# A change to a kernel

A Trainium2 kernel in raw Bass. Each change is traced through the code before it is run; then its result is given, and at the end why.

## The inputs

From the reference program:

~~~python
kernel_name = 'mk_adaln_d2_jaxref_r8_8990a8'
~~~

The reference program's inputs, by name, type and shape:

~~~text
L0_attn_hidden_states: float32 [4, 1024, 128]
L0_attn_Wq: float32 [128, 1024]
L0_attn_Wk: float32 [128, 256]
L0_attn_Wv: float32 [128, 256]
L0_attn_Wo: float32 [1024, 128]
L0_ffn_gate_w: float32 [8, 128]
L0_ffn_w1: float32 [8, 128, 352]
L0_ffn_w2: float32 [8, 176, 128]
L0_c: float32 [4, 128]
L0_wmod: float32 [128, 768]
L1_attn_W_in: float32 [128, 256]
L1_attn_conv_w: float32 [128, 1, 4]
L1_attn_conv_b: float32 [128]
L1_attn_W_xproj: float32 [128, 33]
L1_attn_log_A: float32 [128, 16]
L1_attn_D_param: float32 [128]
L1_attn_W_out: float32 [128, 128]
L1_ffn_router_w: float32 [128, 8]
L1_ffn_w1: float32 [8, 128, 512]
L1_ffn_w2: float32 [8, 512, 128]
L1_ffn_bias: float32 [1, 1, 128]
L1_c: float32 [4, 128]
L1_wmod: float32 [128, 768]
~~~

## The kernel

This version passes the check below. Parts that the changes do not touch are left out, as marked.

~~~python
from contextlib import ExitStack
import numpy as np
import concourse.bass as bass
from concourse import mybir
F32 = mybir.dt.float32
F32R = mybir.dt.float32r
I32 = mybir.dt.int32
BF16 = mybir.dt.bfloat16
ALU = mybir.AluOpType
ACT = mybir.ActivationFunctionType
AX = mybir.AxisListType.X
P = 128
BATCH, SEQ, HID = 4, 1024, 128
TOK = BATCH * SEQ
TILES = TOK // P
TPB = SEQ // P
BANK = 512
# ... lines 18 to 28 left out
        self.sem = on.sem if on else ctx.enter_context(nc.semaphore(name))
        self.step, self.n, self.at = step, on.n if on else 0, {}
    def add(self, key):
        self.n += self.step
        self.at[key] = self.n
class Steps:
    def __init__(self, nc, ctx, name):
        self.sem = ctx.enter_context(nc.semaphore(name))
# ... lines 37 to 40 left out
class Modulation:
    ROOM = 2 * BATCH + 6 * HID + 2 * BATCH * HID
    COLS, GATES = 3, 11
    def __init__(self, nc, ctx, sems, banks, layer, c_t, wmod, mod_t, gate_bc, rows_bc=None, room=None):
        if room is None:
            room = ctx.enter_context(nc.sbuf_tensor(f"mod{layer}", [P, self.ROOM], F32))
        at = 2 * BATCH
        self.ct, self.sct = room[:, 0:BATCH], room[:, BATCH:at]
        self.wm = room[:, at:at + 6 * HID]
        at += 6 * HID
        self.sign, self.size = (room[:, at + i * BATCH * HID:at + (i + 1) * BATCH * HID].rearrange("p (b n) -> p b n", b=BATCH)
                                for i in range(2))
        self.c_t, self.wmod, self.mod_t, self.gate_bc, self.rows_bc = c_t, wmod, mod_t, gate_bc, rows_bc
        self.ps_col = banks[0][:, 0:6 * BATCH].rearrange("p (j b) -> p j b", b=BATCH)
        self.ps_row = [bank.rearrange("p (b n) -> p b n", b=BATCH) for bank in banks[1:3]]
# ... lines 56 to 74 left out
    def tensor_rows(self, e):
        for w, j in enumerate((2, 5)):
            for b in range(BATCH):
# ... lines 78 to 80 left out
        if self.rows_bc is not None:
            e.wait_ge(self.done.sem, self.GATES)
            for w, j in enumerate((3, 4)):
                for b in range(BATCH):
# ... lines 85 to 114 left out
def row_stats(e, x, stats, mv, tiles, c):
    for i in tiles:
        st = e.bn_stats(stats[:, i, :], x[:, i, :])
    st.then_inc(c.sem, c.up())
    e.wait_ge(c.sem, c.n)
    for i in tiles:
        st = e.bn_aggr(mv[:, i, :], stats[:, i, :])
    st.then_inc(c.sem, c.up())
# ... lines 123 to 126 left out
class Norm:
# ... lines 128 to 165 left out
    def scalar(self, e):
        e.activation(self.std[:, :], self.mv[:, :, 1], ACT.Sqrt, bias=self.eps[:, 0:1]).then_inc(self.had_std.sem, 1)
        for n in range(TILES // 4):
            if not self.on_act(n):
                continue
            b, cols = n * 4 // TPB, slice(n * BANK, (n + 1) * BANK)
# ... lines 172 to 177 left out
    def vector(self, e):
# ... lines 179 to 182 left out
        for i in range(TILES):
# ... lines 184 to 186 left out
            if i % 4 == 3 and not self.on_act(n):
                b, cols = i // TPB, slice(n * BANK, (n + 1) * BANK)
# ... lines 189 to 220 left out
class Split:
# ... lines 222 to 226 left out
    def scalar(self, e):
        for c in range(self.n):
            cc = slice(c * self.width, (c + 1) * self.width)
            e.wait_ge(*self.had(c))
            e.activation(self.hi[:, cc], self.src[:, cc], ACT.Copy).then_inc(self.hi_done, 1)
    def gpsimd(self, e):
        for c in range(self.n):
            cc = slice(c * self.width, (c + 1) * self.width)
            e.wait_ge(self.hi_done, c + 1)
            e.tensor_tensor(self.lo[:, cc], self.src[:, cc], self.hi[:, cc].bitcast(F32), ALU.subtract).then_inc(self.lo_done, 1)
# ... lines 237 to 246 left out
def load_attention(e, a, tensors, x, early, late):
# ... lines 248 to 255 left out
    e.dma_start(x[:, TPB:TILES, :], a["x"][1:BATCH].rearrange("b (t p) n -> p (b t) n", p=P)).then_inc(late, 16)
# ... lines 257 to 265 left out
GROUPS = BATCH * HKV
# ... lines 267 to 339 left out
    for at, step in list(order):
# ... lines 341 to 346 left out
    return sorted(order, key=lambda item: item[0])
def attention(nc, sems, a, h_t, attn_t, wo, ident, eps, zeros, stats, mv, mod_t, gates, slots_in, slots_zero):
# ... lines 349 to 351 left out
    with ExitStack() as ctx:
# ... lines 353 to 356 left out
        def mark(name, step=1):
            return Mark(nc, sems, name, step)
# ... lines 359 to 383 left out
        x_stats, x_std, x_norm, x_turn, x_out = (mark(n) for n in ("x_stats", "x_std", "x_norm", "x_turn", "x_out"))
        for key in ("bn", "aggr", "rstd", "nmr"):
# ... lines 386 to 393 left out
        proj, v_pe, s1_pe, s2_pe, pv_pe, sum_pe, rows_pe, wo_pe = (
            mark(n) for n in ("proj_pe", "v_pe", "s1_pe", "s2_pe", "pv_pe", "sum_pe", "rows_pe", "wo_pe"))
        turned, k_lo, q_lo, s1_max, o_norm, wo_scale = (
            mark(n) for n in ("rot_dve", "k_lo", "q_lo", "s1_max", "o_norm", "wo_scale"))
        row_chain = Steps(nc, sems, "attn_stats")
        rotated, added, causal, summed = mark("rot_pool"), mark("wo_add"), mark("causal"), mark("acc_pool")
        v_copy, hi_act, shift_act, s2_exp, log_l, inv_act = (
            mark(n) for n in ("v_copy", "hi_act", "shift_act", "s2_exp", "log_l", "inv_l"))
        q_in = [{r: mark(f"q_in{i}{r}", 16) for r in range(ROTS) if r % (1 + NPAIR)} for i in range(2)]
        rows_in = [[mark(f"x2_rows{i}{c}", 16) for c in range(NCH)] for i in range(2)]
        x_again = mark("x_again", 16)
# ... lines 405 to 410 left out
        bank, before, had, held = {}, {}, [None] * NBANK, [0.0] * NBANK
        had[0:TPB // 4] = [("turn", 0, n) for n in range(TPB // 4)]
        for at, step in timed:
# ... lines 414 to 508 left out
        def row_of(i):
            return slice(i, i + 1)
# ... lines 511 to 519 left out
        def tensor(e):
# ... lines 521 to 527 left out
            for step in plan:
# ... lines 529 to 534 left out
                elif kind == "rot":
# ... lines 536 to 539 left out
                    cols = slice(g // HKV * SEQ + c * BANK, g // HKV * SEQ + (c + 1) * BANK)
# ... lines 541 to 548 left out
                elif kind == "s1":
                    g, h, qb = key
                    n, qs, c = (qb + 1) * P, slice(qb * P, (qb + 1) * P), qb // QPC
# ... lines 552 to 565 left out
                elif kind == "s2":
                    g, qb, kb = key
                    c = qb // QPC
                    qs, ks = slice(qb * P, (qb + 1) * P), slice(kb * P, (kb + 1) * P)
# ... lines 570 to 618 left out
        def vector(e):
# ... lines 620 to 625 left out
            for i in range(TPB):
                st = e.bn_stats(stats[:, i, :], x[:, i, :])
            st.then_inc(x_stats.sem, 1)
            e.wait_ge(x_stats.sem, x_stats.at[0, "bn"])
            for i in range(TPB):
                st = e.bn_aggr(mv[:, i, :], stats[:, i, :])
            st.then_inc(x_stats.sem, 1)
            mod.vector_cols(e)
            scales(e, 0, slice(0, TPB))
# ... lines 635 to 639 left out
            for step in plan:
# ... lines 641 to 643 left out
                elif kind == "xstat":
# ... lines 645 to 647 left out
                    st = e.bn_stats(stats[:, i, :], x[:, i, :])
                    if i == TILES - 1:
                        st.then_inc(x_stats.sem, 1)
                elif kind == "xscale":
                    e.wait_ge(x_stats.sem, x_stats.at[1, "bn"])
                    for i in range(TPB, TILES):
                        st = e.bn_aggr(mv[:, i, :], stats[:, i, :])
                    st.then_inc(x_stats.sem, 1)
                    scales(e, 1, slice(TPB, TILES))
                elif kind == "rot":
                    g, r = key
                    i, c = rot_order[key], rotation(g, r)[2]
                    cc = slice(c * BANK, (c + 1) * BANK)
# ... lines 661 to 668 left out
                    e.tensor_tensor(rot[i % NROT][:, :], banks(step, BANK), cos[:, cc], ALU.mult)
                    e.stream_shuffle(other[i % NROT][:, :], banks(step, BANK), [k ^ 1 for k in range(32)]).then_inc(turned.sem, 1)
                elif kind == "split":
# ... lines 672 to 674 left out
                    cc = slice(c * BANK, (c + 1) * BANK)
                    e.wait_ge(hi_act.sem, hi_act.at[key])
                    if pair is None:
                        if g >= 3:
                            e.wait_ge(*scores_done(g - 3, NCH - 1))
                        e.scalar_tensor_tensor(k2[g % 3][0:D, cc], rot[i][0:D, :], -float(D) ** -0.5, k1[g % 3][0:D, cc].bitcast(F32),
# ... lines 681 to 713 left out
        def columns(e, b, n, of):
            e.wait_ge(x_turn.sem, x_turn.at[b, n])
            cols = slice(b * SEQ + n * BANK, b * SEQ + (n + 1) * BANK)
# ... lines 717 to 780 left out
        def gpsimd(e):
            e.memset(zeros[:, :, :], 0.0).then_inc(by_pool, 1)
            e.wait_ge(by_pool, 1)
            for step in plan:
                kind, key = step[0], step[1:]
                if kind == "rot":
# ... lines 787 to 789 left out
                    cc = slice(c * BANK, (c + 1) * BANK)
                    e.wait_ge(turned.sem, turned.at[key])
                    e.tensor_tensor(other[i][:, :], other[i][:, :], sin[:, cc], ALU.mult).then_inc(rotated.sem, 1)
# ... lines 793 to 830 left out
        def sync(e):
# ... lines 832 to 837 left out
            for step in plan:
                kind, key = step[0], step[1:]
                if kind == "split" and key in q_lo.at:
# ... lines 841 to 843 left out
                    cc = slice(c * BANK, (c + 1) * BANK)
# ... lines 845 to 847 left out
                    for odd in range(2):
                        h, rows = 2 * pair + odd, slice(odd * D, (odd + 1) * D)
                        e.dma_start(x1[g % 2][0:D, h, cc].bitcast(F32), other[i][rows, :]).then_inc(q_in[g % 2][r].sem, 16)
                    e.wait_ge(q_lo.sem, q_lo.at[key])
                    for odd in range(2):
                        h, rows = 2 * pair + odd, slice(odd * D, (odd + 1) * D)
                        e.dma_start(x1[g % 2][D:P, h, cc].bitcast(F32), rot[i][rows, :]).then_inc(q_in[g % 2][r].sem, 16)
                    for odd in range(2):
                        h, rows = 2 * pair + odd, slice(odd * D, (odd + 1) * D)
                        e.dma_start(x2[g % 2][0:D, h, cc].bitcast(F32), other[i][rows, :]).then_inc(q_in[g % 2][r].sem, 16)
# ... lines 858 to 882 left out
    return (x_again.sem, x_again.at[BATCH - 1]), [q_in[i][r] for i in range(2) for r in q_in[i]], [
# ... lines 884 to 998 left out
def experts_plan():
    behind = {}
    def put(n, c, *steps):
        behind.setdefault(n * NC + c, []).extend(steps)
# ... lines 1003 to 1021 left out
    for k in range(NCHUNK * NC):
# ... lines 1023 to 1027 left out
        plan += behind.get(k, [])
# ... lines 1029 to 1031 left out
def experts(nc, sems, a, x, x_again, attn_t, wo, stats, mv, mod_t, gates, rows_bc, gate, iota, ident, eps, slots_zero, h_t, later):
# ... lines 1033 to 1036 left out
    with ExitStack() as ctx:
# ... lines 1038 to 1061 left out
        ct, sct, wm = sb("ct", [P, BATCH]), sb("sct", [P, BATCH]), sb("wm", [P, 6 * HID])
        sign, size = (sb(n, [P, BATCH, HID]) for n in ("sign", "size"))
# ... lines 1064 to 1072 left out
        tr_pe, up0_pe, up1_pe, rep_pe, dn_pe, comb_copy, silu_act, both_dve, hid_dve, scale_dve, add_pool = (
            sem(n) for n in ("tr", "up0", "up1", "rep", "dn", "comb_t", "silu", "both", "hid", "scale", "add"))
# ... lines 1075 to 1077 left out
        PARTS = (slice(0, TILES - TPB), slice(TILES - TPB, TILES))
# ... lines 1079 to 1093 left out
        def w_cols(c):
            return slice(c * P, (c + 1) * P)
        def tensor(e):
            for step in plan:
# ... lines 1098 to 1136 left out
                elif kind == "mod":
                    if k == 0:
                        e.wait_ge(mod_in, 32)
                        e.wait_ge(mod_silu, 1)
                        for j in range(6):
                            mm = e.matmul(bank[:, j * BATCH:(j + 1) * BATCH], wm[:, j * HID:(j + 1) * HID], sct[:, :], start=True, stop=True)
                    else:
                        j = (2, 5, 3, 4)[k - 1]
                        for b in range(BATCH):
# ... lines 1146 to 1148 left out
                elif kind == "up":
                    k = step[1]
                    n, c = divmod(k, NC)
                    cols, bank = slice(n * BANK, (n + 1) * BANK), ps_up[k % 2]
# ... lines 1153 to 1183 left out
        def route(e, p):
            c = route_chain
            first, end = PHASES[p]
            ts, shape = slice(4 * first, 4 * end), [P, 4 * (end - first), E0]
# ... lines 1188 to 1214 left out
        def weights(e, p):
            c = route_chain
            first, end = PHASES[p]
            ts, shape = slice(4 * first, 4 * end), [P, 4 * (end - first), E0]
# ... lines 1219 to 1240 left out
        def modulation(e, part):
# ... lines 1242 to 1244 left out
            if part == 0:
                cols = ps_c[i % 2][:, 0:6 * BATCH].rearrange("p (j b) -> p j b", b=BATCH)
# ... lines 1247 to 1251 left out
            row = ps_c[i % 2].rearrange("p (b n) -> p b n", b=BATCH)
# ... lines 1253 to 1263 left out
        def vector(e):
            for step in plan:
# ... lines 1266 to 1271 left out
                elif kind == "scale":
                    n = step[1]
                    e.wait_ge(out_pe, n + 1)
                    e.tensor_tensor(scaled[n][:, :, :], ps_c[turn["out", n] % 2].rearrange("p (j n) -> p j n", n=HID),
                                    gates[0][0][:, BATCH - 1:BATCH, :].to_broadcast([P, 4, HID]), ALU.mult).then_inc(out_scale, 1)
# ... lines 1277 to 1329 left out
        def scalar(e):
            e.wait_ge(zeroed, 2)
            for step in plan:
# ... lines 1333 to 1372 left out
                elif kind == "exp":
                    p = step[1]
                    ts = slice(4 * PHASES[p][0], 4 * PHASES[p][1])
# ... lines 1376 to 1392 left out
        def gpsimd(e):
# ... lines 1394 to 1396 left out
            for step in plan:
# ... lines 1398 to 1415 left out
                elif kind == "ln":
                    n = step[1]
                    cols = slice(n * BANK, (n + 1) * BANK)
# ... lines 1419 to 1425 left out
                elif kind == "scale":
                    n = step[1]
                    late = slice(TILES - TPB + 4 * n, TILES - TPB + 4 * n + 4)
# ... lines 1429 to 1455 left out
FG = P // NST
NG = HID // FG
NC2 = SEQ // BANK
SET = 4
NHC = 2 * SET
NDA, AHEAD, NST_BUF = 5, 3, 4
NX, NW = 5, 2
def group_at(i):
    return i % SET * (NG // SET) + i // SET
def scan_plan():
    def prepare(b):
        steps = [[("norm", b, c), ("turn", b, c)] for c in range(NC2)]
        for c in range(NC2):
# ... lines 1469 to 1471 left out
        steps += [[("rep", b, 0, 0)], [("rep", b, 0, 1), ("delta", b)], [("rep", b, 1, 0), ("delta_b", b)], [("rep", b, 1, 1)]]
        return steps + [[]] * (NG - len(steps))
    plan = []
    for c in range(NC2):
        plan += [("conv", 0, c, j) for j in reversed(range(TAPS))] + [("u", 0, c)]
    plan += [("table", 0), ("raw", 0, 0), ("raw", 0, 1), ("soft", 0), ("rep", 0, 0, 0), ("rep", 0, 0, 1), ("delta", 0), ("delta_b", 0),
             ("rep", 0, 1, 0), ("rep", 0, 1, 1)]
    pend = []
    def summed():
# ... lines 1481 to 1483 left out
        if i == NG - 1:
            plan.append(("y", b))
    for b in range(BATCH):
        ahead = prepare(b + 1) if b + 1 < BATCH else [[]] * NG
        for g in range(NG):
# ... lines 1489 to 1493 left out
            if g == NG - 1 and b + 1 < BATCH:
                plan.append(("b_in", b + 1))
            if b == 0 and g == NG - 3:
                plan += [("z", 0, 0), ("z", 0, 1), ("table", 0)]
            if b and g in (3, 4):
                plan.append(("out", b - 1, g - 3))
            if b and g in (5, 6):
                plan.append(("stats", b - 1, g - 5))
    while pend:
        summed()
    for n in range(TPB // 4):
        plan.append(("out", BATCH - 1, n))
    for n in range(TPB // 4):
        plan.append(("stats", BATCH - 1, n))
    return plan
LATER = 8
def scan_weights(e, a, w_in, weights, loaded):
    w_x, w_out, cw, cb, dp, log_a, fold = weights
    e.dma_start(w_in[:, :], a["w_in"]).then_inc(loaded, 16)
    e.dma_start(w_x[:, :], a["w_xproj"]).then_inc(loaded, 16)
    e.dma_start(w_out[:, :], a["w_out"]).then_inc(loaded, 16)
    e.dma_start(cw[:, :], a["conv_w"]).then_inc(loaded, 16)
    e.dma_start(cb[:, :], a["conv_b"]).then_inc(loaded, 16)
    e.dma_start(dp[:, :], a["d_param"]).then_inc(loaded, 16)
    e.dma_start(log_a[:, :], a["log_a"].rearrange("(c n) g -> n c g", n=NST)).then_inc(loaded, 16)
    e.dma_start(fold[:, :], a["fold"].rearrange("(c n) j -> n c j", n=NST)).then_inc(loaded, 16)
def selective_scan(nc, sems, a, u_mem, w_in, x, h_t, spare, wo, marks, weights, loaded, mod_t, gate_bc, ident, eps, stats, mv):
    plan = scan_plan()
    w_x, w_out, cw, cb, dp, log_a, fold = weights
    with ExitStack() as ctx:
        def sb(n, s=(P, SEQ), dt=F32):
            return ctx.enter_context(nc.sbuf_tensor(f"m_{n}", list(s), dt))
        def pb(n, s):
            return ctx.enter_context(nc.psum_tensor(f"m_{n}", s, F32))
        def mark(n, step=1):
            return Mark(nc, sems, f"m_{n}", step, marks.pop())
        def sem(n):
            return sems.enter_context(nc.semaphore(f"m_{n}"))
        w_b, w_c, w_d = sb("w_b", (P, NST, FG)), sb("w_c", (P, NST, FG)), sb("w_d", (P, P))
        a_neg = sb("a_neg", (P, NG))
        log_var, rstd, nmr = (sb(n, (P, TILES)) for n in ("log_var", "rstd", "nmr"))
        xn = [sb(f"xn{i}", (P, 4, HID)) for i in range(2)]
        z = [sb(f"z{i}") for i in range(2)]
        u = [sb(f"u{i}") for i in range(2)]
        w_tap = sb("w_tap", (P, TAPS, HID))
        raw, soft, delta = sb("raw"), sb("soft"), [sb(f"delta{i}") for i in range(2)]
        x_rep = [sb(f"x_rep{i}") for i in range(NX)]
        brep, crep = sb("brep"), [sb(f"crep{i}") for i in range(2)]
        da, st = [sb(f"da{i}") for i in range(NDA)], [sb(f"st{i}") for i in range(NST_BUF)]
        hc = [spare[:, i * SEQ:(i + 1) * SEQ] for i in range(SET)] + [sb(f"hc{i}") for i in range(SET, NHC)]
        y = wo[:, :, :, :].rearrange("p k j n -> p (k j n)")
        w_gated, diag = sb("w_gated", (P, BATCH, HID)), sb("diag", (P, P))
        ps_y = [pb(f"ps_y{i}", [P, BANK]) for i in range(2)]
        ps_w = [pb(f"ps_w{i}", [P, BANK]) for i in range(NW)]
        ps_b, ps_bu = pb("ps_b", [P, SEQ]), pb("ps_bu", [P, SEQ])
        consts, a_exp, a_ready, rstd_act, nmr_dve, gated_pool, u_out = (
            sem(n) for n in ("const", "a", "a_neg", "rstd", "nmr", "gated", "u_out"))
# ... lines 1551 to 1558 stand in the diff
        row_chain = Steps(nc, sems, "m_stats")
        shared = [step for step in plan if step[0] in ("turn", "z", "raw", "rep", "out") or step[0] == "conv" and step[3] == TAPS - 1]
        turn = {step: i for i, step in enumerate(shared)}
        w_pe.add("taps")
        for step in plan:
            kind, key = step[0], step[1:]
            if step in turn and kind != "conv" or kind == "conv" and key[2] == 0:
                w_pe.add(step)
            if kind in ("u", "z", "raw", "rep", "turn"):
                act.add(step)
            elif kind == "norm":
                x_norm.add(key)
            elif kind == "soft":
                act.add(step), act.add(step), act.add(step)
            elif kind == "delta":
                delta_dve.add(step)
            elif kind == "delta_b":
                (delta_b_pool if key[0] else delta_dve).add(step)
# ... lines 1577 to 1584 stand in the diff
                last_pe.add(key[0])
                for c in range(NC2):
                    for m in (y_act, y_pool) if key[0] < BATCH - 1 else (y_last,):
                        m.add(key + (c,))
            elif kind == "out":
                add_act.add(key)
        def bank_read(step):
            past = shared[turn[step] - NW]
            if past[0] == "out":
                return add_act.sem, add_act.at[past[1:]]
            if past[0] == "conv":
                return act.sem, act.at["u", past[1], past[2]]
            return act.sem, act.at[past]
        def y_made(key):
            m = y_pool if key[0] < BATCH - 1 else y_last
            return m.sem, m.at[key]
        def b_ready(b):
            return (act.sem, act.at["b_in", b]) if b else (delta_dve.sem, delta_dve.at["delta_b", 0])
        def behind(b, g, by):
            n = b * NG + g - by
            return divmod(n, NG) if n >= 0 else None
        def cols(b, c):
            return slice(b * SEQ + c * BANK, b * SEQ + (c + 1) * BANK)
        def tensor(e):
            e.wait_ge(loaded, LATER * 16)
            for j in range(TAPS):
                mm = e.matmul(ps_bu[:, j * HID:(j + 1) * HID], cw[:, j:j + 1].to_broadcast([P, P]), ident[:, :], start=True, stop=True)
            mm.then_inc(w_pe.sem, 1)
            e.wait_ge(consts, 1)
            for step in plan:
                kind, key = step[0], step[1:]
                if step in turn:
                    bank = ps_w[turn[step] % NW]
                    if turn[step] >= NW:
                        e.wait_ge(*bank_read(step))
                if kind == "conv":
                    b, c, j = key
                    back = TAPS - 1 - j
                    skip = back if c == 0 else 0
                    at = b * SEQ + c * BANK - back
                    if b:
                        e.wait_ge(act.sem, act.at["turn", b, c])
                    mm = e.matmul(ps_w[turn["conv", b, c, TAPS - 1] % NW][:, skip:BANK], w_tap[:, j, :], h_t[:, at + skip:at + BANK],
                                  start=j == TAPS - 1, stop=j == 0)
                    if j == 0:
                        mm.then_inc(w_pe.sem, 1)
                elif kind == "turn":
                    e.wait_ge(x_norm.sem, x_norm.at[key])
                    for j in range(4):
                        mm = e.transpose(bank[:, j * P:(j + 1) * P], xn[key[1]][:, j, :], ident[:, :])
                    mm.then_inc(w_pe.sem, 1)
                elif kind == "z":
                    b, c = key
                    e.matmul(bank[:, :], w_in[:, HID:2 * HID], h_t[:, cols(b, c)], start=True, stop=True).then_inc(w_pe.sem, 1)
                elif kind == "raw":
                    b, c = key
                    e.wait_ge(consts, 4)
                    e.wait_ge(act.sem, act.at["u", b, c])
                    e.matmul(bank[:, :], w_d[:, :], u[b % 2][:, c * BANK:(c + 1) * BANK], start=True, stop=True).then_inc(w_pe.sem, 1)
                elif kind == "rep":
                    b, w, c = key
                    e.matmul(bank[:, :], (w_b, w_c)[w][:, :, :], u[b % 2][:, c * BANK:(c + 1) * BANK],
                             start=True, stop=True).then_inc(w_pe.sem, 1)
                elif kind == "out":
                    b, n = key
                    e.wait_ge(gated_pool, 2)
                    e.wait_ge(*y_made(key))
                    for j in range(4):
                        blk = slice((n * 4 + j) * P, (n * 4 + j + 1) * P)
                        e.matmul(bank[:, j * HID:(j + 1) * HID], y[:, blk], w_gated[:, b, :], start=True, stop=False)
                        mm = e.matmul(bank[:, j * HID:(j + 1) * HID], ident[:, :], x[:, b * TPB + n * 4 + j, :], start=False, stop=True)
                    mm.then_inc(w_pe.sem, 1)
                elif kind == "sum":
                    b, g = key
                    w0, tile = P - FG - FG * g, P // SET
                    e.wait_ge(hc_pool.sem, hc_pool.at[b, g * SET + SET - 1])
                    if g == 0 and b:
                        e.wait_ge(y_act.sem, y_act.at[b - 1, NC2 - 1])
                    if g == 1:
                        e.wait_ge(gated_pool, 2)
                        for c in range(NC2):
                            e.matmul(ps_y[c][:, :], diag[:, :], u[b % 2][:, c * BANK:(c + 1) * BANK], start=False, stop=False)
                    for c in range(NC2):
                        for m in range(SET):
                            mm = e.matmul(ps_y[c][m * tile:(m + 1) * tile, :], fold[:, w0:w0 + tile],
                                          hc[(b * NG + g * SET + m) % NHC][:, c * BANK:(c + 1) * BANK],
                                          start=g == 0, stop=g == NG // SET - 1)
# ... lines 1672 to 1677 stand in the diff
            e.tensor_tensor(w_tap[:, :, :], ps_bu[:, 0:TAPS * HID].rearrange("p (j n) -> p j n", j=TAPS),
                            w_in[:, 0:HID].rearrange("p (o n) -> p o n", o=1).to_broadcast([P, TAPS, HID]), ALU.mult).then_inc(consts, 1)
            e.tensor_copy(w_b[:, :, :], w_x[:, 0:NST].rearrange("p (n o) -> p n o", o=1).to_broadcast([P, NST, FG])).then_inc(consts, 1)
            e.tensor_copy(w_c[:, :, :], w_x[:, NST:2 * NST].rearrange("p (n o) -> p n o", o=1).to_broadcast([P, NST, FG])).then_inc(consts, 1)
            e.tensor_copy(w_d[:, :], w_x[:, 2 * NST:2 * NST + 1].to_broadcast([P, P])).then_inc(consts, 1)
            e.wait_ge(a_exp, 1)
            e.tensor_scalar(a_neg[:, :], a_neg[:, :], -1.0, None, ALU.mult).then_inc(a_ready, 1)
            e.wait_ge(rstd_act, 2)
            refine(e, rstd[:, TPB:TILES], mv[:, TPB:TILES, 1], nmr[:, TPB:TILES], row_chain)
            e.scalar_tensor_tensor(nmr[:, TPB:TILES], mv[:, TPB:TILES, 0], -1.0, rstd[:, TPB:TILES], ALU.mult, ALU.mult).then_inc(nmr_dve, 1)
            for step in plan:
                kind, key = step[0], step[1:]
                if kind == "delta":
                    b, = key
                    e.wait_ge(act.sem, act.at["soft", b])
                    if b >= 2:
                        e.wait_ge(y_pe.sem, y_pe.at[b - 2, NG // SET - 1])
                    e.scalar_tensor_tensor(delta[b % 2][:, :], raw[:, :], 0.0, soft[:, :], ALU.max, ALU.add).then_inc(delta_dve.sem, 1)
                elif kind == "delta_b" and key[0] == 0:
                    e.wait_ge(delta_dve.sem, delta_dve.at["delta", 0])
# ... lines 1698 to 1717 stand in the diff
                        cc = slice(c * BANK, (c + 1) * BANK)
                        if c < NC2 - 1:
                            e.wait_ge(last_pe.sem, last_pe.at[b])
                        else:
                            e.wait_ge(y_pe.sem, y_pe.at[b, NG // SET - 1])
                        e.wait_ge(w_pe.sem, w_pe.at["out", b - 1, c])
                        e.wait_ge(act.sem, act.at["z", b, c])
                        e.tensor_tensor(y[:, cc], ps_y[c][:, :], z[b % 2][:, cc], ALU.mult).then_inc(y_last.sem, 1)
                elif kind == "stats":
                    b, n = key
                    tile = b * TPB + n * 4
                    e.wait_ge(add_act.sem, add_act.at[key])
                    row_stats(e, x, stats, mv, range(tile, tile + 4), row_chain)
        def scalar(e):
            e.wait_ge(loaded, LATER * 16)
            e.preload_act_table_set("natural_log_exp_and_others")
            e.activation(a_neg[:, :], log_a[:, :], ACT.Exp).then_inc(a_exp, 1)
            e.activation(log_var[:, TPB:TILES], mv[:, TPB:TILES, 1], ACT.Ln, bias=eps[:, 0:1]).then_inc(rstd_act, 1)
            e.wait_ge(rstd_act, 1)
            e.activation(rstd[:, TPB:TILES], log_var[:, TPB:TILES], ACT.Exp, scale=-0.5).then_inc(rstd_act, 1)
            for step in plan:
                kind, key = step[0], step[1:]
                if kind in ("turn", "z", "raw", "rep"):
                    bank = ps_w[turn[step] % NW]
                    e.wait_ge(w_pe.sem, w_pe.at[step])
                if kind == "norm":
                    b, c = key
                    e.wait_ge(nmr_dve, 1)
                    if b >= 2:
                        e.wait_ge(w_pe.sem, w_pe.at["turn", b - 1, c])
                    for j in range(4):
                        i = b * TPB + 4 * c + j
                        t = e.activation(xn[c][:, j, :], x[:, i, :], ACT.Identity, bias=nmr[:, i:i + 1], scale=rstd[:, i:i + 1])
                    t.then_inc(x_norm.sem, 1)
                elif kind == "turn":
                    b, c = key
                    e.activation(h_t[:, cols(b, c)], bank[:, :], ACT.Identity, bias=mod_t[:, 0, b:b + 1],
                                 scale=mod_t[:, 1, b:b + 1]).then_inc(act.sem, 1)
                elif kind == "u":
                    b, c = key
                    e.wait_ge(w_pe.sem, w_pe.at["conv", b, c, 0])
                    if b >= 2:
                        e.wait_ge(y_pe.sem, y_pe.at[b - 2, NG // SET - 1])
                    e.activation(u[b % 2][:, c * BANK:(c + 1) * BANK], ps_w[turn["conv", b, c, TAPS - 1] % NW][:, :], ACT.Silu,
                                 bias=cb[:, 0:1]).then_inc(act.sem, 1)
                elif kind == "z":
                    b, c = key
                    if b >= 2:
                        e.wait_ge(y_pool.sem, y_pool.at[b - 2, NC2 - 1])
                    e.activation(z[b % 2][:, c * BANK:(c + 1) * BANK], bank[:, :], ACT.Silu).then_inc(act.sem, 1)
                elif kind == "table":
                    e.preload_act_table_set("natural_log_exp_and_others")
                elif kind == "y" and key[0] < BATCH - 1:
                    b, = key
                    for c in range(NC2):
                        if c < NC2 - 1:
                            e.wait_ge(last_pe.sem, last_pe.at[b])
                        else:
                            e.wait_ge(y_pe.sem, y_pe.at[b, NG // SET - 1])
                        if b:
                            e.wait_ge(w_pe.sem, w_pe.at["out", b - 1, c])
                        e.activation(y[:, c * BANK:(c + 1) * BANK], ps_y[c][:, :], ACT.Copy).then_inc(y_act.sem, 1)
                elif kind == "out":
                    b, n = key
                    tile = b * TPB + n * 4
                    e.wait_ge(w_pe.sem, w_pe.at[step])
                    e.activation(x[:, tile:tile + 4, :], ps_w[turn[step] % NW][:, :].rearrange("p (j n) -> p j n", j=4),
                                 ACT.Copy).then_inc(add_act.sem, 1)
                elif kind == "raw":
                    b, c = key
                    if b:
                        e.wait_ge(delta_dve.sem, delta_dve.at["delta", b - 1])
                    e.activation(raw[:, c * BANK:(c + 1) * BANK], bank[:, :], ACT.Copy).then_inc(act.sem, 1)
                elif kind == "soft":
                    b, = key
                    at = act.at[step]
                    e.wait_ge(act.sem, at - 3)
                    e.activation(soft[:, :], raw[:, :], ACT.Abs).then_inc(act.sem, 1)
                    e.wait_ge(act.sem, at - 2)
                    e.activation(soft[:, :], soft[:, :], ACT.Exp, scale=-1.0).then_inc(act.sem, 1)
                    e.wait_ge(act.sem, at - 1)
                    e.activation(soft[:, :], soft[:, :], ACT.Ln, bias=1.0).then_inc(act.sem, 1)
# ... lines 1800 to 1806 stand in the diff
                    if w and b >= 2:
                        e.wait_ge(y_pe.sem, y_pe.at[b - 2, NG // SET - 1])
                    elif not w and b:
                        e.wait_ge(*b_ready(b - 1))
                    e.activation((brep, crep[b % 2])[w][:, c * BANK:(c + 1) * BANK], bank[:, :], ACT.Copy).then_inc(act.sem, 1)
                elif kind == "group":
                    at = key[0] * NG + key[1]
                    for n in range(at + AHEAD if at else 0, min(at + AHEAD + 1, BATCH * NG)):
                        b, g = divmod(n, NG)
                        e.wait_ge(a_ready, 1)
                        e.wait_ge(delta_dve.sem, delta_dve.at["delta", b])
                        if behind(b, g, NDA):
                            e.wait_ge(scan_dve.sem, scan_dve.at[behind(b, g, NDA)])
                        e.activation(da[n % NDA][:, :], delta[b % 2][:, :], ACT.Exp, scale=a_neg[:, group_at(g):group_at(g) + 1]).then_inc(da_act.sem, 1)
        def gpsimd(e):
            e.wait_ge(loaded, LATER * 16)
            e.tensor_tensor(w_gated[:, :, :], gate_bc[:, :, :], w_out[:, :].rearrange("p (o n) -> p o n", o=1).to_broadcast([P, BATCH, HID]),
                            ALU.mult).then_inc(gated_pool, 1)
            e.tensor_scalar(diag[:, :], ident[:, :], dp[:, 0:1], None, ALU.mult).then_inc(gated_pool, 1)
            for step in plan:
                kind, key = step[0], step[1:]
                if kind == "group":
                    b, g = key
                    r = (b * NG + g) % NST_BUF
                    e.wait_ge(scan_dve.sem, scan_dve.at[key])
                    if behind(b, g, NHC):
                        past, i = behind(b, g, NHC)
                        e.wait_ge(y_pe.sem, y_pe.at[past, i // SET])
                    e.tensor_tensor(hc[(b * NG + g) % NHC][:, :], st[r][:, :], crep[b % 2][:, :], ALU.mult).then_inc(hc_pool.sem, 1)
                elif kind == "delta_b" and key[0]:
                    b, = key
                    e.wait_ge(delta_dve.sem, delta_dve.at["delta", b])
                    e.wait_ge(act.sem, act.at["rep", b, 0, NC2 - 1])
                    e.tensor_tensor(brep[:, :], brep[:, :], delta[b % 2][:, :], ALU.mult).then_inc(delta_b_pool.sem, 1)
                elif kind == "y" and key[0] < BATCH - 1:
                    b, = key
                    for c in range(NC2):
                        cc = slice(c * BANK, (c + 1) * BANK)
                        e.wait_ge(y_act.sem, y_act.at[b, c])
                        e.wait_ge(act.sem, act.at["z", b, c])
                        e.tensor_tensor(y[:, cc], y[:, cc], z[b % 2][:, cc], ALU.mult).then_inc(y_pool.sem, 1)
        def sync(e):
            for step in plan:
                kind, key = step[0], step[1:]
                if kind == "u":
                    b, c = key
                    cc = slice(c * BANK, (c + 1) * BANK)
                    e.wait_ge(act.sem, act.at[step])
                    e.dma_start(u_mem[b, :, cc], u[b % 2][:, cc]).then_inc(u_out, 16)
                elif kind == "group":
                    at = key[0] * NG + key[1]
                    for n in range(at + NX - 1 if at else 0, min(at + NX, BATCH * NG)):
                        b, g = divmod(n, NG)
# ... lines 1860 to 1866 stand in the diff
            block.vector(vector)
            block.scalar(scalar)
            block.gpsimd(gpsimd)
            block.sync(sync)
def capacity_experts(nc, sems, w_split, slots, consts_in, past, x, h, room, old_rows, w2, bias_bc, gate_bc, ident, slots_in, slots_out, out):
    NF = F1 // P
    NSLOT = E1 * CAPACITY
    SB = CAPACITY // P
    NBUF, N = 3, 2 * E1
    slot, weight = slots.slot, slots.weight
    w_hi, w_lo = w_split.hi, w_split.lo
    with ExitStack() as ctx:
        def sb(n, s, dt=F32):
            return ctx.enter_context(nc.sbuf_tensor(f"c_{n}", s, dt))
        def sem(n):
            return sems.enter_context(nc.semaphore(f"c_{n}"))
        got = sb("got", [P, 2, TILES, HID])
        rows = old_rows + [sb(f"rows{i}", [P, SB, HID]) for i in range(len(old_rows), NBUF)]
        xt_hi, xt_lo = ([sb(f"{n}{i}", [P, CAPACITY], F32R) for i in range(2)] for n in ("xt_hi", "xt_lo"))
        hid = [sb(f"hid{i}", [P, NF, CAPACITY]) for i in range(2)]
        res = [room[:, i * SB * HID:(i + 1) * SB * HID].rearrange("p (s n) -> p s n", n=HID) for i in range(2)]
        ps_up = [ctx.enter_context(nc.psum_tensor(f"c_up{i}", [P, 2, BANK], F32)) for i in range(2)]
        ps_tr = ctx.enter_context(nc.psum_tensor("c_tr", [P, BANK], F32))
        ps_dn = ctx.enter_context(nc.psum_tensor("c_dn", [P, SB, HID], F32))
        got_zero, tr_pe, up_pe, dn_pe, parts, gelu, res_act, first, done = (
            sem(n) for n in ("zero", "tr", "up", "dn", "parts", "gelu", "res", "first", "mixed"))
        rows_in, res_out, stored = past[0:NBUF], past[NBUF:NBUF + 2], past[NBUF + 2]
        scattered = [sem(f"scatter{k}") for k in range(2)]
        gathered0, gathered1 = sem("gather0"), [sem(f"gather1_{m}") for m in range(4)]
        mixing = Steps(nc, sems, "c_mix")
        def tensor(e):
            slots.tensor(e)
            def begin(n):
                r = n % NBUF
                e.wait_ge(rows_in[r].sem, rows_in[r].n + (n // NBUF + 1) * 16)
                if n:
                    e.wait_ge(parts, 2 * n)
                for j in range(SB):
                    mm = e.transpose(ps_tr[:, j * P:(j + 1) * P], rows[r][:, j, :], ident[:, :])
                mm.then_inc(tr_pe, 1)
            def up(n):
                e_, i = n % E1, n % 2
                e.wait_ge(parts, 2 * n + 2)
                e.wait_ge(w_split.lo_done, e_ + 1)
                for j in range(NF // 2):
                    if n:
                        e.wait_ge(gelu, 2 * n - 1 + j)
                    for m in range(2):
                        f = slice(e_ * F1 + (2 * j + m) * P, e_ * F1 + (2 * j + m + 1) * P)
                        e.matmul(ps_up[j][:, m, :], w_hi[:, f], xt_hi[i][:, :], start=True, stop=False)
                        e.matmul(ps_up[j][:, m, :], w_hi[:, f], xt_lo[i][:, :], start=False, stop=False)
                        mm = e.matmul(ps_up[j][:, m, :], w_lo[:, f], xt_hi[i][:, :], start=False, stop=True)
                    mm.then_inc(up_pe, 1)
            def down(n):
# ... lines 1921 to 1936 left out
        def vector(e):
# ... lines 1938 to 1949 left out
            def mix_first(m):
                ts = slice(4 * m, 4 * m + 4)
# ... lines 1952 to 1964 left out
            for m in range(TILES // 4):
                ts, b = slice(4 * m, 4 * m + 4), m * 4 // TPB
# ... lines 1967 to 2014 left out
        def sync(e):
# ... lines 2016 to 2035 left out
            for m in range(TILES // 4):
                b, ts = m * 4 // TPB, slice(4 * m, 4 * m + 4)
# ... lines 2038 to 2046 left out
def program(nc, a, out):
    with ExitStack() as sems, ExitStack() as ctx:
# ... lines 2049 to 2059 left out
        mod_t = [sb(f"mod_t{i}", [P, 6, BATCH]) for i in range(2)]
        gates = [[sb(f"gate0{w}", [P, BATCH, HID]) for w in range(2)]]
# ... lines 2062 to 2071 left out
        gates.append([sb(f"gate1{w}", [P, BATCH, HID]) for w in range(2)])
        rows_bc = [sb(f"rows_bc{w}", [P, BATCH, HID]) for w in range(2)]
        w_in = sb("w_in", [P, 2 * HID])
        gate, iota = sb("gate_0", [P, E0]), sb("iota_0", [P, E0])
        scan_tiles = [sb(f"m_{n}", shape) for n, shape in (
            ("w_x", (P, 2 * NST + 1)), ("w_out", (P, HID)), ("cw", (P, TAPS)), ("cb", (P, 1)), ("dp", (P, 1)), ("log_a", (P, NG)),
            ("fold", (P, 2 * P - FG)))]
        scan_in = sem("m_in")
        u_mem = nc.dram_tensor("u_mem", (BATCH, P, SEQ), F32, kind="Internal").ap()
# ... lines 2081 to 2134 left out
def kernel(**inputs):
# ... lines 2136 to 2158 left out
    out = nc.dram_tensor("out_x", (BATCH, SEQ, HID), F32, kind="ExternalOutput").ap()
# ... lines 2160 to 2162 left out
~~~

## The check

Each version is built for the chip and then run in the instruction-level simulator with its race detector on. The run must end, and the outputs must be finite and agree with the reference within bounds. A version can fail by a data race, a semaphore race, a deadlock, NaN or inf, wrong values, a read of memory that it has not written, or a refusal by the build. The simulator fills memory that was never written with NaN and refuses most reads of bytes that still belong to an earlier tile.

## Change 1, to the kernel above

~~~diff
--- before.py
+++ after.py
@@ -1551,8 +1551,8 @@
         x_in = [sem(f"x_in{i}") for i in range(NX)]
         x_norm = mark("x_norm")
         w_pe, y_pe = mark("w_pe"), mark("y_pe")
-        act, delta_dve, bu_dve, scan_dve, y_act = (
-            mark(n) for n in ("act", "delta", "bu", "scan", "y"))
+        act, delta_dve, bu_dve, half_dve, scan_dve, y_act = (
+            mark(n) for n in ("act", "delta", "bu", "half", "scan", "y"))
         y_pool, y_last, delta_b_pool = mark("y_pool"), mark("y_last"), mark("delta_b")
         last_pe = mark("last_pe")
         da_act, hc_pool, add_act = mark("da"), mark("hc"), mark("add")
@@ -1577,8 +1577,10 @@
             elif kind == "b_in":
                 act.add(step)
             elif kind == "group":
-                for m in (da_act, bu_dve, scan_dve, hc_pool):
+                for m in (da_act, half_dve, scan_dve, hc_pool):
                     m.add(key)
+                for c in range(NC2):
+                    bu_dve.add(key + (c,))
             elif kind == "sum":
                 y_pe.add(key)
             elif kind == "y":
@@ -1672,6 +1674,30 @@
                         if g == NG // SET - 1 and c < NC2 - 1:
                             mm.then_inc(last_pe.sem, 1)
                     mm.then_inc(y_pe.sem, 1)
+        HALF = [slice(c * BANK, (c + 1) * BANK) for c in range(NC2)]
+        def g_first(key):
+            return key[1] == 0
+        def product(e, key, c):
+            n, cc = key[0] * NG + key[1], HALF[c]
+            if c == 0:
+                e.wait_ge(x_in[n % NX], (n // NX + 1) * 16)
+            if n:
+                m = (half_dve, scan_dve)[c]
+                e.wait_ge(m.sem, m.at[behind(*key, 1)])
+            e.tensor_tensor(ps_bu[:, cc], x_rep[n % NX][:, cc], ps_b[:, cc], ALU.mult).then_inc(bu_dve.sem, 1)
+        def first_half(e, key):
+            n, cc = key[0] * NG + key[1], HALF[0]
+            e.wait_ge(bu_dve.sem, bu_dve.at[key + (0,)])
+            e.wait_ge(da_act.sem, da_act.at[key])
+            if behind(*key, NST_BUF):
+                e.wait_ge(hc_pool.sem, hc_pool.at[behind(*key, NST_BUF)])
+            e.tensor_tensor_scan(st[n % NST_BUF][:, cc], da[n % NDA][:, cc], ps_bu[:, cc], 0.0, ALU.mult, ALU.add).then_inc(half_dve.sem, 1)
+        def second_half(e, key):
+            n, cc = key[0] * NG + key[1], HALF[1]
+            e.wait_ge(bu_dve.sem, bu_dve.at[key + (1,)])
+            e.wait_ge(half_dve.sem, half_dve.at[key])
+            e.tensor_tensor_scan(st[n % NST_BUF][:, cc], da[n % NDA][:, cc], ps_bu[:, cc], st[n % NST_BUF][:, BANK - 1:BANK],
+                                 ALU.mult, ALU.add).then_inc(scan_dve.sem, 1)
         def vector(e):
             e.wait_ge(loaded, LATER * 16)
             e.wait_ge(w_pe.sem, w_pe.at["taps"])
@@ -1698,20 +1724,19 @@
                     e.wait_ge(act.sem, act.at["rep", 0, 0, NC2 - 1])
                     e.tensor_tensor(ps_b[:, :], brep[:, :], delta[0][:, :], ALU.mult).then_inc(delta_dve.sem, 1)
                 elif kind == "group":
-                    b, g = key
-                    n = b * NG + g
-                    e.wait_ge(x_in[n % NX], (n // NX + 1) * 16)
-                    if g == 0:
-                        e.wait_ge(*b_ready(b))
-                        e.wait_ge(act.sem, act.at["rep", b, 1, NC2 - 1])
-                    if n:
-                        e.wait_ge(scan_dve.sem, scan_dve.at[behind(b, g, 1)])
-                    e.tensor_tensor(ps_bu[:, :], x_rep[n % NX][:, :], ps_b[:, :], ALU.mult).then_inc(bu_dve.sem, 1)
-                    e.wait_ge(bu_dve.sem, bu_dve.at[key])
-                    e.wait_ge(da_act.sem, da_act.at[key])
-                    if behind(b, g, NST_BUF):
-                        e.wait_ge(hc_pool.sem, hc_pool.at[behind(b, g, NST_BUF)])
-                    e.tensor_tensor_scan(st[n % NST_BUF][:, :], da[n % NDA][:, :], ps_bu[:, :], 0.0, ALU.mult, ALU.add).then_inc(scan_dve.sem, 1)
+                    if g_first(key):
+                        if key[0]:
+                            second_half(e, behind(*key, 1))
+                        e.wait_ge(*b_ready(key[0]))
+                        e.wait_ge(act.sem, act.at["rep", key[0], 1, NC2 - 1])
+                        product(e, key, 0)
+                    else:
+                        product(e, key, 0)
+                        second_half(e, behind(*key, 1))
+                    first_half(e, key)
+                    product(e, key, 1)
+                    if key == (BATCH - 1, NG - 1):
+                        second_half(e, key)
                 elif kind == "y" and key[0] == BATCH - 1:
                     b, = key
                     for c in range(NC2):
@@ -1800,7 +1825,7 @@
                 elif kind == "b_in":
                     b, = key
                     e.wait_ge(delta_b_pool.sem, delta_b_pool.at["delta_b", b])
-                    e.wait_ge(bu_dve.sem, bu_dve.at[b - 1, NG - 1])
+                    e.wait_ge(bu_dve.sem, bu_dve.at[b - 1, NG - 1, NC2 - 1])
                     e.activation(ps_b[:, :], brep[:, :], ACT.Copy).then_inc(act.sem, 1)
                 elif kind == "rep":
                     b, w, c = key
@@ -1860,7 +1885,7 @@
                         rows = slice(group_at(g) * FG, (group_at(g) + 1) * FG)
                         e.wait_ge(u_out, (b + 1) * NC2 * 16)
                         if n >= NX:
-                            e.wait_ge(bu_dve.sem, bu_dve.at[behind(b, g, NX)])
+                            e.wait_ge(bu_dve.sem, bu_dve.at[behind(b, g, NX) + (NC2 - 1,)])
                         e.dma_start(x_rep[n % NX][:, :], u_mem[b, rows, :].rearrange("(o c) t -> o c t", o=1).to_broadcast([NST, FG, SEQ])).then_inc(x_in[n % NX], 16)
         with nc.Block() as block:
             block.tensor(tensor)
~~~

### Trace

1. The diff, hunk by hunk.
 - Marks: adds `half_dve` between `bu_dve` and `scan_dve`, so one more `marks.pop()`.
 - Counting loop: `half_dve` counts once per group; `bu_dve` now counts twice, under `key + (c,)`.
 - Helpers `product`, `first_half`, `second_half`: work on 512-column halves of `ps_bu`, `ps_b`, `x_rep`, `da` and `st`.
 - Vector `group` branch: replaced by a staggered sequence of those helpers.
 - Scalar `b_in`: waits for `bu_dve.at[b - 1, NG - 1, NC2 - 1]`.
 - Sync: the `x_rep` refill waits for `bu_dve.at[behind(b, g, NX) + (NC2 - 1,)]`.

2. Marks. Each scan mark is `Mark(nc, sems, f"m_{n}", step, marks.pop())`. The old code pops 15 times: `x_norm`, two, five, three, one, three. The new code pops 16. The list's contents are left out, as is the tail of `attention`'s return. The visible attention marks include 5 in the `x_stats` line, 8 in the `proj` line, 6, 4 and 6, which is 29 candidates, but which enter the list is not printed. `self.n = on.n if on else 0` starts each mark from its semaphore's old total, so a shift in which semaphore goes to which name does not alter the relative counts. Nothing printed shows a shortage.

3. Counts on `bu_dve`. Does the issue order match the order of `add`? The plan adds (0,0,0), (0,0,1), (0,1,0), (0,1,1), giving base+1 to base+4. Vector at group 0 issues product(0,0), first_half(0), product(0,1). At group 1 it issues product(1,0), second_half(0), first_half(1), product(1,1). The increments fall in the same order. `half_dve` and `scan_dve` each rise once per group, in group order, and only vector raises them. The two outside uses of `bu_dve.at` carry the third index, so no lookup uses an old key.

4. Reuse of `ps_bu`. It is 1024 fp32, 4 KiB, two 2 KiB banks; `HALF[0]` and `HALF[1]` are one bank each.
 - product(1,0) overwrites bank 0, which first_half(0) reads. `m = (half_dve, scan_dve)[c]` makes it wait for half_dve of group 0.
 - product(1,1) overwrites bank 1, which second_half(0) reads. It waits for scan_dve of group 0, raised by second_half(0), which is earlier on the queue.
 - In a middle trip, n=9, the waits are half_dve of 8 and scan_dve of 8, both already issued.
 - At n=0 there is no such wait. The taps' read of `ps_bu` by the `w_tap` multiply is ordered by `consts`: `raw` waits `consts` at 4, `soft` waits on it through act, `delta` waits on `soft`, and the group waits on `b_ready(0)`. That chain encloses both halves.

5. Read-after-write on the same engine. The Trainium skill, on VectorE, states that the drain between two instructions does not make a same-engine read of fresh data safe, and a [P,1] statistic used as the next scalar is its example. The new `st[n % NST_BUF][:, BANK - 1:BANK]` initial is such an operand. second_half has `e.wait_ge(half_dve.sem, half_dve.at[key])`, and first_half raises that at completion, so the column has landed. The scans read products after `bu_dve.at[key + (0,)]` and `key + (1,)`. Both are closed by semaphores.

6. Legality and value of that operand. The two scan tensors are `da` in SBUF and `ps_bu` in PSUM, only one from PSUM; the scalar is fp32 [P,1] in SBUF on partition 0, the same quadrant as `da`. The skill's page on VectorE names a pointer scalar on `tensor_tensor_scan`, so the form exists. The recurrence is state = da·state + bu. Column 512 starts from column 511's state, just as the single scan would. The output columns 512 to 1023 do not overlap column 511.

7. Waits removed with the old block. `x_in` remains, for c=0 only; product(n,1) is later on the same queue, so it starts past that wait. `da_act` and `hc_pool` stay in first_half, before second_half of the same group on that queue. The first-of-batch waits for `b_ready` and `rep` w=1 remain before product(key,0).

8. Other engines' overwrites.
 - `da` slot: scalar waits scan_dve of n-5, raised by the second half, itself after the first half. Both reads are over.
 - `x_rep` slot: sync waits bu_dve c=1 of n-5; that value cannot be reached without c=0.
 - `st` slot: gpsimd waits scan_dve of the key, so both halves are written when `hc` reads 1024 columns. Vector refills after hc_pool of n-4.
 - `ps_b`: `b_in` waits for product c=1 of the last group of b-1, so the ACT write meets no vector read of that bank.

9. Can the postponed second_half deadlock? second_half(n) is issued only in group n+1's step. At a batch edge, vector issues second_half(b-1, NG-1) before `e.wait_ge(*b_ready(key[0]))`. `b_in` itself needs product(NG-1, 1), which needs scan NG-2, issued in group NG-1. So even if scalar sits at `y` waiting for y_pe, and that for hc of NG-1, vector reaches the needed scan without it.

10. Scalar's lookahead: at group n it prepares n+3, which waits scan_dve of n-2; that scan is issued in vector's group n-1. Sync at group n waits bu_dve of n-1. first_half(n) waits hc_pool of n-4, whose scan was issued at n-3. None needs a later vector step.

11. Vector steps between two groups. `stats` at g=5 waits for `out` placed at g=3; a sum after group 3 needs second_half(3), issued at group 4. `delta` waits `soft`; `prepare` puts delta in a step of its own with `rep`, and its exact distance to `soft` lies in lines left out, as does the placing of `summed`. For delta of batch 2, the needed y_pe of batch 0 depends on a scan issued at the start of group (1,0), before prepared steps with delta follow. No cycle appears in the printed lines.

12. The last trip. `key == (BATCH - 1, NG - 1)` issues second_half at once, after product(key,1). The final `y` then waits y_pe with every scan issued, so no half is dropped.

13. Weighing. The riskiest new access is the carry column of `st`; `e.wait_ge(half_dve.sem, half_dve.at[key])` closes it. The remaining doubt is the extra pop from a list whose length is left out, and the unseen placement of sums. The forecast is that the version passes.

Verdict before the run: it passes the check (chance of passing: 86 in 100).

### Result

The version passed the check. It also gave the right result on a Trainium2 chip.

## Why change 1 passed

A near version failed with a data race:

~~~text
RaceCondition: Single-core race (core 0)
WRITE(m_ps_bu) without proper synchronization with prior op READ(m_ps_bu) which is DVE instruction #1916, but this WRITE is only synchronized with DVE instructions through #1915.
Prior Instruction I-18244 : DVE TensorScalarPtr wait:S[s1_max]>=513 out=[dt.float32@m_st0_set:[[1024, 128], [1, 1024]]] in=[dt.float32@m_da0_set:[[1024, 128], [1, 1024]], 0, dt.float32@m_ps_bu_set:[[1024, 128], [1, 1024]]] op0=AluOpType.mult reverse0=False op1=AluOpType.add reverse1=False apply_transpose=False is_tensor_scalar_addr=False is_scalar_tensor_tensor=True is_tensor_tensor_scan=True negate_second_output=False  update:S[acc_pool]++1
[cut]
~~~

From that version to this one (the hunks that bear on the fault; 4 others are left out):

~~~diff
--- before.py
+++ after.py
@@ -1673,4 +1675,28 @@
                             mm.then_inc(last_pe.sem, 1)
                     mm.then_inc(y_pe.sem, 1)
+        HALF = [slice(c * BANK, (c + 1) * BANK) for c in range(NC2)]
+        def g_first(key):
+            return key[1] == 0
+        def product(e, key, c):
+            n, cc = key[0] * NG + key[1], HALF[c]
+            if c == 0:
+                e.wait_ge(x_in[n % NX], (n // NX + 1) * 16)
+            if n:
+                m = (half_dve, scan_dve)[c]
+                e.wait_ge(m.sem, m.at[behind(*key, 1)])
+            e.tensor_tensor(ps_bu[:, cc], x_rep[n % NX][:, cc], ps_b[:, cc], ALU.mult).then_inc(bu_dve.sem, 1)
+        def first_half(e, key):
+            n, cc = key[0] * NG + key[1], HALF[0]
+            e.wait_ge(bu_dve.sem, bu_dve.at[key + (0,)])
+            e.wait_ge(da_act.sem, da_act.at[key])
+            if behind(*key, NST_BUF):
+                e.wait_ge(hc_pool.sem, hc_pool.at[behind(*key, NST_BUF)])
+            e.tensor_tensor_scan(st[n % NST_BUF][:, cc], da[n % NDA][:, cc], ps_bu[:, cc], 0.0, ALU.mult, ALU.add).then_inc(half_dve.sem, 1)
+        def second_half(e, key):
+            n, cc = key[0] * NG + key[1], HALF[1]
+            e.wait_ge(bu_dve.sem, bu_dve.at[key + (1,)])
+            e.wait_ge(half_dve.sem, half_dve.at[key])
+            e.tensor_tensor_scan(st[n % NST_BUF][:, cc], da[n % NDA][:, cc], ps_bu[:, cc], st[n % NST_BUF][:, BANK - 1:BANK],
+                                 ALU.mult, ALU.add).then_inc(scan_dve.sem, 1)
         def vector(e):
             e.wait_ge(loaded, LATER * 16)
@@ -1699,16 +1725,17 @@
                     e.tensor_tensor(ps_b[:, :], brep[:, :], delta[0][:, :], ALU.mult).then_inc(delta_dve.sem, 1)
                 elif kind == "group":
-                    b, g = key
-                    n = b * NG + g
-                    e.wait_ge(x_in[n % NX], (n // NX + 1) * 16)
-                    if g == 0:
-                        e.wait_ge(*b_ready(b))
-                        e.wait_ge(act.sem, act.at["rep", b, 1, NC2 - 1])
-                    e.tensor_tensor(ps_bu[:, :], x_rep[n % NX][:, :], ps_b[:, :], ALU.mult).then_inc(bu_dve.sem, 1)
-                    e.wait_ge(bu_dve.sem, bu_dve.at[key])
-                    e.wait_ge(da_act.sem, da_act.at[key])
-                    if behind(b, g, NST_BUF):
-                        e.wait_ge(hc_pool.sem, hc_pool.at[behind(b, g, NST_BUF)])
-                    e.tensor_tensor_scan(st[n % NST_BUF][:, :], da[n % NDA][:, :], ps_bu[:, :], 0.0, ALU.mult, ALU.add).then_inc(scan_dve.sem, 1)
+                    if g_first(key):
+                        if key[0]:
+                            second_half(e, behind(*key, 1))
+                        e.wait_ge(*b_ready(key[0]))
+                        e.wait_ge(act.sem, act.at["rep", key[0], 1, NC2 - 1])
+                        product(e, key, 0)
+                    else:
+                        product(e, key, 0)
+                        second_half(e, behind(*key, 1))
+                    first_half(e, key)
+                    product(e, key, 1)
+                    if key == (BATCH - 1, NG - 1):
+                        second_half(e, key)
                 elif kind == "y" and key[0] == BATCH - 1:
                     b, = key
~~~

The easiest place to break is `ps_bu`. Each group's product overwrites the columns that the preceding group's scan reads, and both instructions are on VectorE. In the new code `m = (half_dve, scan_dve)[c]` with `e.wait_ge(m.sem, m.at[behind(*key, 1)])` holds each half's product until the scan of that same half has completed. The kernel before the change did this at full width with `e.wait_ge(scan_dve.sem, scan_dve.at[behind(b, g, 1)])`.

The near version's group branch has no such line: its product follows the `x_in` wait and, at g == 0, the `b_ready` and `rep` waits. Its message names a WRITE of `m_ps_bu` against DVE instruction #1916, a READ by a 1024-column scan, with order known only through #1915. In the printed code only the `taps` matmuls, which run before every scan, and the groups' products write `ps_bu`, so the WRITE is the next group's product, though the cut message does not print it.

The rule comes from the message: a place on the same VectorE queue does not count as order, so a semaphore wait or an explicit drain must cover the earlier read. The same need at the carry column `st[n % NST_BUF][:, BANK - 1:BANK]` is met by `e.wait_ge(half_dve.sem, half_dve.at[key])`; there the Trainium skill's VectorE page supports it, warning of stale scalar operands. The near version on a chip: not run.

The trace in hindsight. Step 4 decided the case: it pairs bank 0 with `half_dve` and bank 1 with `scan_dve`, the order of product after scan that the near version leaves out at full width. Step 5 closes the carry column. Recounted: 15 pops become 16; `bu_dve` rises twice per group; `da` and `x_rep` return after 5 groups, `st` after 4. Step 2 rested on the left-out length of the `marks` list, and step 11 on the left-out placement of `summed` and of the prepared steps. The pass settles both for this plan: the extra `marks.pop()` is served, and the postponed second halves do not deadlock.

To carry over. When a VectorE product and scan that share a PSUM buffer are split into halves and interleaved, check that each half's overwrite follows a wait or an explicit drain that covers the scan that last read that half, and that the read of the carried scalar follows one that covers the scan that wrote it.
